# Combine phase reworked: first-residual loads split off and started early, output stores moved to the gpsimd queue, activation table set preloaded by name, expert index load moved on the tensor engine

A Trainium2 kernel in raw Bass, reviewed for correctness before it was run.

## The reference

~~~python
import numpy as np
import jax
import jax.numpy as jnp
def _softmax(x, axis=-1):
    return jax.nn.softmax(x, axis=axis)
def _gelu(x):
    return jax.nn.gelu(x, approximate=True)
def _silu(x):
    return jax.nn.silu(x)
def _sigmoid(x):
    return jax.nn.sigmoid(x)
def _layernorm(x, axis=-1, eps=1e-05):
    m = jnp.mean(x, axis=axis, keepdims=True)
    v = jnp.var(x, axis=axis, keepdims=True)
    return (x - m) / jnp.sqrt(v + eps)
def _scatter_add(tgt, idx, src, axis=0):
    return tgt.at[idx].add(src)
def _segment_sum(src, seg, n):
    return jax.ops.segment_sum(src, seg, n)
kernel_name = 'mk_adj_ffn_d1_adj_r2_215cf8'
def setup_inputs(seed: int=0):
    np.random.seed(seed)
    _w = jnp.asarray
    def _rec_inputs():
        import jax
        import jax.numpy as jnp
        _gk = jax.random.key(seed)
        x = -0.0002928 + 1 * jax.random.normal(jax.random.fold_in(_gk, 1), (64, 128, 128), jnp.float32)
        _a = jax.random.bernoulli(jax.random.fold_in(_gk, 2), 0.0625, (64, 128, 128))
        _a = jnp.logical_or(_a, jnp.swapaxes(_a, -1, -2))
        _a = jnp.logical_or(_a, jnp.eye(128, dtype=bool))
        adj = _a.astype(jnp.int32)
        return (x, adj)
    x, adj = _rec_inputs()
    def _L0_gnn_setup():
        import jax, jax.numpy as jnp
        import numpy as np
        NEG_INF = -1000000000.0
        LEAKY_SLOPE = 0.2
        key = jax.random.key(seed)
        k1, k2, k3, k4 = jax.random.split(key, 4)
        B, N, D_in, D_out = (8, 1024, 128, 128)
        x = jax.random.normal(k1, (B, N, D_in), dtype=jnp.float32)
        adj_matrix = jax.random.randint(k2, (B, N, N), 0, 2, dtype=jnp.int32)
        W = jax.random.normal(k3, (D_out, D_in), dtype=jnp.float32) / np.sqrt(D_in)
        a = jax.random.normal(k4, (1, 2 * D_out), dtype=jnp.float32) / np.sqrt(2 * D_out)
        return {'x': x, 'adj_matrix': adj_matrix, 'W': W, 'a': a}
    _L0_gnn_all = _L0_gnn_setup()
    _L0_gnn_in = {k: v for k, v in _L0_gnn_all.items() if k in ('W', 'a')}
    del _L0_gnn_all
    def _L0_ffn_setup():
        import jax, jax.numpy as jnp
        import numpy as np
        B, S, H, F, E, K = (8, 2048, 128, 256, 16, 2)
        EPS = 1e-05
        key = jax.random.key(seed)
        ks = jax.random.split(key, 9)
        sc = 0.02
        return {'x': jax.random.normal(ks[0], (B, S, H), dtype=jnp.float32), 'gate_w': jax.random.normal(ks[1], (H, E), dtype=jnp.float32) * sc, 'gate_b': jnp.zeros((E,), dtype=jnp.float32), 'w1': jax.random.normal(ks[2], (E, H, F), dtype=jnp.float32) * sc, 'b1': jnp.zeros((E, F), dtype=jnp.float32), 'w2': jax.random.normal(ks[3], (E, F, H), dtype=jnp.float32) * sc, 'b2': jnp.zeros((E, H), dtype=jnp.float32), 'gamma': jnp.ones((H,), dtype=jnp.float32), 'beta': jnp.zeros((H,), dtype=jnp.float32)}
    _L0_ffn_all = _L0_ffn_setup()
    _L0_ffn_in = {k: v for k, v in _L0_ffn_all.items() if k in ('gate_w', 'gate_b', 'w1', 'b1', 'w2', 'b2', 'gamma', 'beta')}
    del _L0_ffn_all
    return {'x': x, 'adj': adj, 'L0_gnn_W': _L0_gnn_in['W'], 'L0_gnn_a': _L0_gnn_in['a'], 'L0_ffn_gate_w': _L0_ffn_in['gate_w'], 'L0_ffn_gate_b': _L0_ffn_in['gate_b'], 'L0_ffn_w1': _L0_ffn_in['w1'], 'L0_ffn_b1': _L0_ffn_in['b1'], 'L0_ffn_w2': _L0_ffn_in['w2'], 'L0_ffn_b2': _L0_ffn_in['b2'], 'L0_ffn_gamma': _L0_ffn_in['gamma'], 'L0_ffn_beta': _L0_ffn_in['beta']}
def reference(x, adj, L0_gnn_W, L0_gnn_a, L0_ffn_gate_w, L0_ffn_gate_b, L0_ffn_w1, L0_ffn_b1, L0_ffn_w2, L0_ffn_b2, L0_ffn_gamma, L0_ffn_beta):
    import jax
    import jax.numpy as jnp
    def _L0_gnn_ref(x, adj_matrix, W, a):
        import jax, jax.numpy as jnp
        import numpy as np
        NEG_INF = -1000000000.0
        LEAKY_SLOPE = 0.2
        h = jnp.einsum('bnd,od->bno', x, W)
        D = h.shape[-1]
        a_left, a_right = (a[0, :D], a[0, D:])
        e = (h @ a_left)[:, :, None] + (h @ a_right)[:, None, :]
        e = jnp.where(e > 0, e, LEAKY_SLOPE * e)
        e = jnp.where(adj_matrix == 0, NEG_INF, e)
        alpha = jax.nn.softmax(e, axis=-1)
        return jnp.einsum('bij,bjd->bid', alpha, h)
    def _L0_ffn_ref(x, gate_w, gate_b, w1, b1, w2, b2, gamma, beta):
        import jax, jax.numpy as jnp
        import numpy as np
        B, S, H, F, E, K = (8, 2048, 128, 256, 16, 2)
        EPS = 1e-05
        gate_logits = x @ gate_w + gate_b
        topk_vals, topk_idx = jax.lax.top_k(gate_logits, K)
        topk_w = jax.nn.softmax(topk_vals, axis=-1)
        h = jax.nn.relu(jnp.einsum('bsh,ehf->bsef', x, w1) + b1)
        expert_out = jnp.einsum('bsef,efh->bseh', h, w2) + b2
        sel = jnp.take_along_axis(expert_out, topk_idx[:, :, :, None], axis=2)
        moe = jnp.sum(topk_w[..., None] * sel, axis=2)
        y = x + moe
        mu = jnp.mean(y, axis=-1, keepdims=True)
        var = jnp.var(y, axis=-1, keepdims=True)
        return (y - mu) / jnp.sqrt(var + EPS) * gamma + beta
    x = x + _L0_gnn_ref(_layernorm(x, axis=-1), adj, L0_gnn_W, L0_gnn_a)
    x = x + _L0_ffn_ref(_layernorm(x, axis=-1), L0_ffn_gate_w, L0_ffn_gate_b, L0_ffn_w1, L0_ffn_b1, L0_ffn_w2, L0_ffn_b2, L0_ffn_gamma, L0_ffn_beta)
    return x
_drawn_inputs = setup_inputs
def setup_inputs(seed=0):
    import zlib
    import numpy as np
    out = dict(_drawn_inputs(seed))
    spreads = {'L0_ffn_gate_b': (0.0, 0.1),
     'L0_ffn_b1': (0.0, 0.8),
     'L0_ffn_b2': (0.0, 0.1),
     'L0_ffn_gamma': (1.0, 0.2),
     'L0_ffn_beta': (0.0, 0.1)}
    factors = {'L0_ffn_w1': 3.696, 'L0_ffn_w2': 2.906}
    for name, (base, spread) in spreads.items():
        noise = np.random.default_rng([zlib.crc32(name.encode()), seed]).standard_normal(out[name].shape)
        drawn = base * np.exp(spread * noise) if base else spread * noise
        out[name] = jnp.asarray(drawn.astype(out[name].dtype))
    for name, factor in factors.items():
        out[name] = (out[name] * factor).astype(out[name].dtype)
    return out
~~~

## The kernel before

This version passed the check below.

Parts that the change does not touch are left out, as marked.

~~~python
from contextlib import ExitStack
import concourse.bass as bass
from concourse import mybir
F32 = mybir.dt.float32
BF16 = mybir.dt.bfloat16
I32 = mybir.dt.int32
U32 = mybir.dt.uint32
ALU = mybir.AluOpType
ACT = mybir.ActivationFunctionType
X = mybir.AxisListType.X
P = 128
G, N, D = 64, 128, 128
E, F, K = 16, 256, 2
FH = F // P
CH = 8
NC = G // CH
ROUNDS = NC // 2
GR = 4
TOK = G * N
T = 2 * P
RW = D + 4
REGION = TOK + T
TILES = 80
SPARE = TILES - TOK * K // T
RING = 4
TROUNDS = TILES // RING
NOWHERE = 1 << 20
SLOPE = 0.2
EPS = 1e-5
FAR = -1e30
WB = F + FH
# ... lines 32 to 41 left out
def wait(eng, sem, value):
    if not (isinstance(value, int) and value <= 0):
        eng.wait_ge(sem, value)
def rounds(eng, n, body):
    body(0, True, False)
    with eng.Fori(1, n - 1) as r:
        body(r, False, False)
    body(n - 1, False, True)
def build(nc, x, adj, W, a, gate_w, gate_b, w1, b1, w2, b2, gamma, beta, out):
    xs_buf = nc.dram_tensor("expert_rows", (E * REGION + SPARE * T, RW), F32, kind="Internal").ap()
    y_buf = nc.dram_tensor("results", (TOK * K, D), F32, kind="Internal").ap()
    x1_buf = nc.dram_tensor("x1_rows", (NC, P, CH * D), F32, kind="Internal").ap()
    u_buf = nc.dram_tensor("u_rows", (NC, P, CH * D), F32, kind="Internal").ap()
    x_v = x.rearrange("(c k) n d -> c n k d", k=CH)
    adj_v = adj.rearrange("(c k) n m -> c n k m", k=CH)
    out_v = out.rearrange("(c k) n d -> c n k d", k=CH)
    x1_v = x1_buf.rearrange("c n (k d) -> c n k d", k=CH)
    u_v = u_buf.rearrange("c n (k d) -> c n k d", k=CH)
    y_v = y_buf.rearrange("(c k n j) d -> c n k (j d)", k=CH, n=N, j=K)
    with ExitStack() as ctx:
        def sb(name, shape, dt=F32):
            return ctx.enter_context(nc.sbuf_tensor(name, shape, dt))
        def sem(name):
            return ctx.enter_context(nc.semaphore(name))
        def sems(names):
            return [sem(n) for n in names.split()]
        bank = [ctx.enter_context(nc.psum_tensor(f"bank{i}", [P, 512], F32)) for i in range(8)]
# ... lines 69 to 78 left out
        FILL = 8
# ... lines 80 to 82 left out
        WT = sb("WT", [P, D])
# ... lines 84 to 93 left out
        iota_t = sb("iota_t", [P, 1])
        xs = [sb(f"xs{i}", [P, CH, D]) for i in range(2)]
        adj_sb = [sb(f"adj{i}", [P, CH, N], I32) for i in range(2)]
        xn = [sb(f"xn{i}", [P, CH, D]) for i in range(2)]
        x1 = [sb(f"x1{i}", [P, CH, D]) for i in range(2)]
        u = [[sb(f"u{i}_{j}", [P, CH, RW]) for j in range(K)] for i in range(2)]
        xT = [sb(f"xT{i}", [P, GR * N]) for i in range(2)]
# ... lines 101 to 132 left out
        skip = sb("skip", [P, E])
        tab_i = sb("tab_i", [2, P], I32)
        tail_i = sb("tail_i", [P, E], I32)
        rows = [sb(f"rows{i}", [P, 2, RW]) for i in range(RING)]
        place = [sb(f"place{i}", [P, 2], U32) for i in range(RING)]
        y_sb = [sb(f"y_sb{i}", [P, 2, D]) for i in range(RING)]
        rowsT = [sb(f"rowsT{i}", [P, T]) for i in range(2)]
        w1t = [sb(f"w1t{i}", [P, WB]) for i in range(2)]
        hid = [[sb(f"hid{i}_{j}", [P, T]) for j in range(FH)] for i in range(2)]
        yt = [sb(f"yt{i}", [P, CH, K * D]) for i in range(2)]
        wt = [sb(f"wt{i}", [P, K * CH]) for i in range(2)]
        x1b = [sb(f"x1b{i}", [P, CH, D]) for i in range(2)]
        scaled = [sb(f"scaled{i}", [P, CH, D]) for i in range(2)]
        (small_in, loaded, ones_set, ident_set, consts, vec_done, pool_done, prep_done, prep_copied,
         pool_turns) = sems(
            "small_in loaded ones_set ident_set consts vec_done pool_done prep_done prep_copied "
            "pool_turns")
        x_in = sems("x_in0 x_in1")
        adj_in = sems("adj_in0 adj_in1")
        (moments1, guess1, scale1, xn_ready, xT_done, xT_ready, h_done, h_ready, mask_ready, z_done,
         y_ready, max_ready, exp_ready, pT_done, pT_ready, pv_done, x1_done, moments2, guess2,
         u_ready, u2_ready, uT_done, uT_ready, gate_done, both_ready, rank_done, gap_ready,
         odds_ready, pos_ready, seen_ready) = sems(
            "moments1 guess1 scale1 xn_ready xT_done xT_ready h_done h_ready mask_ready z_done "
            "y_ready max_ready exp_ready pT_done pT_ready pv_done x1_done moments2 guess2 "
            "u_ready u2_ready uT_done uT_ready gate_done both_ready rank_done gap_ready "
            "odds_ready pos_ready seen_ready")
        ln_done = sems("ln_done0 ln_done1")
        x1_out = sems("x1_out0 x1_out1")
        u_out = sems("u_out0 u_out1")
        sent = sems("sent0 sent1")
        (emptied, count_done, tiles_ready, cum_done, tab_ready, tab_done, tables_ready,
         tails_ready) = sems(
            "emptied count_done tiles_ready cum_done tab_ready tab_done tables_ready tails_ready")
        rows_in = [sem(f"rows_in{i}") for i in range(RING)]
        y_sent = [sem(f"y_sent{i}") for i in range(RING)]
        (rowsT_done, rowsT_ready, place_ready, w1_ready, hid_done, hid_ready, y_done,
         y_added) = sems("rowsT_done rowsT_ready place_ready w1_ready hid_done hid_ready y_done y_added")
        c_moments, c_guess, c_scale, c_normed, c_scaled, c_added, out_ready = sems(
            "c_moments c_guess c_scale c_normed c_scaled c_added out_ready")
        c_in = sems("c_in0 c_in1")
        out_done = sems("out_done0 out_done1")
        SMALL, LOADS, POOL_CONSTS, FILLS = 4, 7, 13, SPARE * 2 // FILL
        block = ctx.enter_context(nc.Block())
        @block.sync
        def _(sp):
            def load_chunk(c, par):
                sp.dma_start(xs[par][:], x_v[c]).then_inc(x_in[par], 16)
                sp.dma_start(adj_sb[par][:], adj_v[c]).then_inc(adj_in[par], 16)
            with nc.allow_non_contiguous_dma(reason="vectors with one element to a partition"):
                sp.dma_start(xs[0][:], x_v[0]).then_inc(x_in[0], 16)
                sp.dma_start(W_sb[:], W).then_inc(small_in, 16)
                sp.dma_start(a_sb[:], a.rearrange("r (k o) -> o (r k)", k=2)).then_inc(small_in, 16)
                sp.dma_start(adj_sb[0][:], adj_v[0]).then_inc(adj_in[0], 16)
                sp.dma_start(gw[:], gate_w).then_inc(small_in, 16)
                sp.dma_start(gb[:], gate_b.rearrange("(o e) -> o e", o=1).to_broadcast([P, E])).then_inc(small_in, 16)
                load_chunk(1, 1)
                w1_v = w1_sb[:].rearrange("p (e f) -> p e f", e=E)
                sp.dma_start(w1_v[:, :, 0:F], w1.rearrange("e h f -> h e f")).then_inc(loaded, 16)
                for j in range(FH):
                    sp.dma_start(w1_v[:, :, F + j], b1[:, j * P:(j + 1) * P].rearrange("e p -> p e")).then_inc(loaded, 16)
                sp.dma_start(w2_sb[:].rearrange("p (e j d) -> p e j d", e=E, j=FH),
                             w2.rearrange("e (j p) d -> p e j d", p=P)).then_inc(loaded, 16)
                sp.dma_start(b2_sb[:].rearrange("p e d -> p (e d)"),
                             b2.rearrange("(o e) d -> o (e d)", o=1).to_broadcast([P, E * D])).then_inc(loaded, 16)
                sp.dma_start(gamma_sb[:], gamma.rearrange("(o d) -> o d", o=1).to_broadcast([P, D])).then_inc(loaded, 16)
                sp.dma_start(beta_sb[:], beta.rearrange("(o d) -> o d", o=1).to_broadcast([P, D])).then_inc(loaded, 16)
            sp.wait_ge(pool_done, POOL_CONSTS)
            for n in range(FILLS):
                at = E * REGION + n * FILL * P
                sp.dma_start(xs_buf[at:at + FILL * P, :].rearrange("(p k) w -> p k w", p=P), empty[:]).then_inc(emptied, 16)
            def attention_io(r, first, last):
                for par in range(2):
                    c = 2 * r + par
                    sp.wait_ge(x1_done, 2 * c + 2)
                    sp.dma_start(x1_v[c], x1[par][:]).then_inc(x1_out[par], 16)
                    if not last:
                        load_chunk(c + 2, par)
                    sp.wait_ge(u_ready, 2 * c + 2)
                    sp.dma_start(u_v[c], u[par][0][:, :, 0:D]).then_inc(u_out[par], 16)
            rounds(sp, ROUNDS, attention_io)
            sp.wait_ge(tails_ready, 1)
            with sp.Fori(0, E) as e:
                start = sp.value_load(tail_i[0:1, bass.ds(e, 1)], min_val=0, max_val=E * REGION - T)
                sp.dma_start(xs_buf[bass.ds(start, T), :].rearrange("(p k) w -> p k w", k=2), empty[:, 0:2, :]).then_inc(emptied, 16)
            sp.wait_ge(tables_ready, 1)
            sp.wait_ge(emptied, 16 * (E + FILLS))
            for par in range(2):
                sp.wait_ge(sent[par], ROUNDS * CH * K * 16)
            def load_rows(i, q):
                row = sp.value_load(tab_i[1:2, bass.ds(i, 1)], min_val=0, max_val=E * REGION + (SPARE - 1) * T)
                sp.dma_start(rows[q][:], xs_buf[bass.ds(row, T), :].rearrange("(p k) w -> p k w", k=2)).then_inc(rows_in[q], 16)
            for q in range(RING):
                load_rows(q, q)
            with sp.Fori(0, TROUNDS - 1) as r:
                for q in range(RING):
                    i = RING * r + q
                    sp.wait_ge(rowsT_done, i + 1)
                    sp.wait_ge(place_ready, i + 1)
                    load_rows(i + RING, q)
            def load_tokens(c, par):
                sp.dma_start(yt[par][:], y_v[c]).then_inc(c_in[par], 16)
                sp.dma_start(x1[par][:], x1_v[c]).then_inc(c_in[par], 16)
                sp.dma_start(u[par][0][:, :, 0:D], u_v[c]).then_inc(c_in[par], 16)
            for q in range(RING):
                sp.wait_ge(y_sent[q], 32 * TROUNDS)
            for par in range(2):
                sp.wait_ge(x1_out[par], 16 * ROUNDS)
                sp.wait_ge(u_out[par], 16 * ROUNDS)
                load_tokens(par, par)
            def combine_io(r, first, last):
                for par in range(2):
                    c = 2 * r + par
                    sp.wait_ge(out_ready, c + 1)
                    sp.dma_start(out_v[c], xs[par][:]).then_inc(out_done[par], 16)
                    if not last:
                        load_tokens(c + 2, par)
            rounds(sp, ROUNDS, combine_io)
            for par in range(2):
                sp.wait_ge(out_done[par], 16 * ROUNDS)
        @block.vector
        def _(dve):
            v = nc.vector
            S = Steps(dve, vec_done)
            def bc(ap, shape):
                return ap.to_broadcast(shape)
            def mean_and_var(w):
                m = nrm[w]
                me, qe, mo, qo = (stat[w][:, :, i] for i in (1, 2, 4, 5))
                s = [S.did(v.tensor_tensor(m[:, 2, :], me, mo, ALU.subtract)),
                     S.did(v.tensor_tensor(m[:, 3, :], qe, qo, ALU.add)),
                     S.did(v.tensor_tensor(m[:, 1, :], me, mo, ALU.add))]
                S.wait(s[0])
                S.did(v.scalar_tensor_tensor(out=m[:, 4, :], in0=m[:, 2, :], scalar=0.25, in1=m[:, 2, :],
                                             op0=ALU.mult, op1=ALU.mult))
                S.wait(s[1])
                S.did(v.tensor_scalar(m[:, 5, :], m[:, 3, :], 1.0 / D, EPS, ALU.mult, ALU.add))
                S.wait(s[2])
                s = S.did(v.tensor_scalar(m[:, 0, :], m[:, 1, :], 0.5, None, ALU.mult))
                S.wait(s - 1)
                return v.tensor_tensor(m[:, 6, :], m[:, 4, :], m[:, 5, :], ALU.add)
            def rstd(w):
                m = nrm[w]
                S.wait(S.did(v.tensor_tensor(m[:, 1, :], m[:, 7, :], m[:, 7, :], ALU.mult)))
                S.wait(S.did(v.tensor_tensor(m[:, 2, :], m[:, 1, :], m[:, 6, :], ALU.mult)))
                S.wait(S.did(v.tensor_scalar(m[:, 3, :], m[:, 2, :], -0.5, 1.5, ALU.mult, ALU.add)))
                S.wait(S.did(v.tensor_tensor(m[:, 9, :], m[:, 3, :], m[:, 7, :], ALU.mult)))
            def offset(w):
                return v.scalar_tensor_tensor(out=nrm[w][:, 10, :], in0=nrm[w][:, 0, :], scalar=-1.0,
                                              in1=nrm[w][:, 9, :], op0=ALU.mult, op1=ALU.mult)
            def make_mask(c, par, r):
                dve.wait_ge(adj_in[par], 16 * (r + 1))
                for g in range(2):
                    v.tensor_scalar(mask[g][:], adj_sb[par][:, g * GR:(g + 1) * GR, :].rearrange("p k n -> p (k n)"),
                                    0.0, FAR, ALU.is_equal, ALU.mult).then_inc(mask_ready, 1)
            def first_stat(par, k):
                return S.did(v.bn_stats(stat[0][:, k, :], xs[par][:, k, :]))
            v.memset(ones_b[:], 1.0).then_inc(ones_set, 1)
            S.did(v.memset(seen[:], 0.0))
# ... lines 292 to 324 left out
            def gate(c, par, fill):
# ... lines 326 to 342 left out
                S.wait(s)
                S.did(v.tensor_copy(wt_all[:, bass.ds(c * (K * CH), CH)], top[:, 7, :]))
                S.did(v.tensor_tensor(wt_all[:, bass.ds(c * (K * CH) + CH, CH)], top[:, 7, :], top[:, 5, :], ALU.mult))
                S.wait(s2)
                for j in range(K):
                    s = S.did(v.tensor_tensor(picked[:, j], oh[:, j], rank[:], ALU.mult))
                s2 = S.did(v.tensor_tensor(seen[:], seen[:], seen_new[:], ALU.add))
                S.wait(s)
                with nc.allow_low_precision(reason="one whole number and zeros, added in float32"):
                    v.tensor_reduce(pos[par][:], picked[:].rearrange("p j k e -> p (j k) e"), X, ALU.add).then_inc(pos_ready, 1)
                S.wait(s2)
                v.tensor_copy(seen_b[:], seen[:]).then_inc(seen_ready, 1)
            def chunk(c, par, r, prev, ahead):
# ... lines 356 to 371 left out
                if ahead:
# ... lines 373 to 377 left out
                    offset(0).then_inc(scale1, 1)
                wait(dve, x1_out[par], 16 * r)
                for g in range(2):
                    dve.wait_ge(pv_done, 2 * c + g + 1)
                    S.wait(S.did(v.reciprocal(rsum[g][:], sums[g][:])))
                    for k in range(GR):
                        ins = v.scalar_tensor_tensor(out=x1[par][:, g * GR + k, :], in0=ps_pv[:, k * D:(k + 1) * D],
                                                     scalar=rsum[g][:, k:k + 1], in1=xs[par][:, g * GR + k, :],
                                                     op0=ALU.mult, op1=ALU.add)
                    ins.then_inc(x1_done, 1)
                for g in range(2):
                    dve.wait_ge(x1_done, 2 * c + g + 1)
                    for k in range(GR):
                        s = S.did(v.bn_stats(stat[1][:, g * GR + k, :], x1[par][:, g * GR + k, :]))
                S.wait(s)
                mean_and_var(1).then_inc(moments2, 1)
                wait(dve, sent[par], CH * K * 16 * r)
                wait(dve, u_out[par], 16 * r)
                for j in range(K):
                    d = u[par][j][:, :, D].bitcast(I32)
# ... lines 398 to 400 left out
                for k in range(CH):
                    ins = v.tensor_scalar(u[par][0][:, k, 0:D], x1[par][:, k, :], nrm[1][:, 0, k:k + 1],
                                          nrm[1][:, 9, k:k + 1], ALU.subtract, ALU.mult)
                    if k % GR == GR - 1:
                        ins.then_inc(u_ready, 1)
            start = [0, 0]
            def attention(r, first, last):
                if not first and not last:
                    S.base, S.n = start[0] + (r - 1) * PER_ROUND, 0
                if last:
                    S.base, S.n = start[0] + (ROUNDS - 2) * PER_ROUND, 0
                for par in range(2):
                    chunk(2 * r + par, par, r, not first or par == 1, not last or par == 0)
                if first:
                    start[0] = S.base + S.n
                elif not last:
                    assert S.n == PER_ROUND, S.n
            PER_ROUND = 126
            rounds(dve, ROUNDS, attention)
            gate(NC - 1, 1, lambda: None)
            dve.wait_ge(loaded, 16 * LOADS)
# ... lines 422 to 438 left out
            dve.wait_ge(tab_done, 1)
            v.tensor_copy(tab_i[:], ps_h[0:2, 0:P]).then_inc(tables_ready, 1)
            dve.wait_ge(tables_ready, 1)
            def expert_of(i):
                return dve.value_load(tab_i[0:1, bass.ds(i, 1)], min_val=0, max_val=E - 1)
            def tile_weights(i, q):
                e = expert_of(i)
                wait(dve, hid_ready, FH * (i - 1))
                v.tensor_scalar(w1t[q % 2][:], w1_sb[:, bass.ds(e * WB, WB)], 1.0, None, ALU.mult).then_inc(w1_ready, 1)
            def tiles(r, first, last):
                for q in range(RING):
                    i = RING * r + q
                    if not (last and q == RING - 1):
                        tile_weights(i + 1, q + 1)
                    e = expert_of(i)
                    wait(dve, y_sent[q], 32 * r)
                    dve.wait_ge(rows_in[q], 16 * (r + 1))
                    v.tensor_copy(place[q][:], rows[q][:, :, D].bitcast(U32)).then_inc(place_ready, 1)
                    dve.wait_ge(y_done, i + 1)
                    v.tensor_tensor(y_sb[q][:], ps_y[q % 2][:, 0:T].rearrange("p (k d) -> p k d", k=2),
                                    bc(b2_sb[:, bass.ds(e, 1), :], [P, 2, D]), ALU.add).then_inc(y_added, 1)
            tile_weights(0, 0)
            rounds(dve, TROUNDS, tiles)
            S.base, S.n = S.base + S.n, 0
            def scale(c, par):
                dve.wait_ge(c_normed, c + 1)
                v.tensor_tensor(scaled[par][:], xn[par][:], bc(gamma_sb[:].unsqueeze(1), [P, CH, D]), ALU.mult).then_inc(c_scaled, 1)
            def combine(r, first, last):
                if not first and not last:
                    S.base, S.n = start[0] + (r - 1) * C_ROUND, 0
                if last:
                    S.base, S.n = start[0] + (ROUNDS - 2) * C_ROUND, 0
                for par in range(2):
                    c = 2 * r + par
                    s = S.did(v.tensor_copy(wt[par][:], wt_all[:, bass.ds(c * (K * CH), K * CH)]))
                    S.wait(s)
                    dve.wait_ge(c_in[par], 48 * (r + 1))
                    acc = u[par][1][:, :, 0:D]
                    for j in range(K):
                        for k in range(CH):
                            if j == 1:
                                S.wait(s + 1 + k)
                            S.did(v.scalar_tensor_tensor(out=acc[:, k, :], in0=yt[par][:, k, j * D:(j + 1) * D],
                                                         scalar=wt[par][:, j * CH + k:j * CH + k + 1],
                                                         in1=u[par][0][:, k, 0:D] if j == 0 else acc[:, k, :],
                                                         op0=ALU.mult, op1=ALU.add))
                    for k in range(CH):
                        S.wait(s + 1 + CH + k)
                        S.did(v.bn_stats(stat[1][:, k, :], acc[:, k, :]))
                    S.wait(S.n)
                    mean_and_var(1).then_inc(c_moments, 1)
                    if not first or par == 1:
                        scale(c - 1, 1 - par)
                    dve.wait_ge(c_guess, c + 1)
                    rstd(1)
                    offset(1).then_inc(c_scale, 1)
                if first:
                    start[0] = S.base + S.n
                elif not last:
                    assert S.n == C_ROUND, S.n
            C_ROUND = 2 * (1 + K * CH + CH + 6 + 4)
            rounds(dve, ROUNDS, combine)
            scale(NC - 1, 1)
        @block.scalar
        def _(act):
            s = nc.scalar
            def guess_of(w, n, done):
                s.activation(nrm[w][:, 8, :], nrm[w][:, 6, :], ACT.Ln).then_inc(ln_done[w], 1)
                act.wait_ge(ln_done[w], n)
                s.activation(nrm[w][:, 7, :], nrm[w][:, 8, :], ACT.Exp, scale=-0.5).then_inc(done, 1)
            def norm_rows(dst, src, w):
                for k in range(CH):
                    ins = s.activation(dst[:, k, :], src[:, k, 0:D], ACT.Identity, bias=nrm[w][:, 10, k:k + 1],
                                       scale=nrm[w][:, 9, k:k + 1])
                return ins
            def norm_chunk(c, par):
                act.wait_ge(moments1, c + 1)
                guess_of(0, c + 1, guess1)
                act.wait_ge(scale1, c + 1)
                norm_rows(xn[par], xs[par], 0).then_inc(xn_ready, 1)
            def turned(c):
                for g in range(2):
                    act.wait_ge(xT_done, 2 * c + g + 1)
                    s.activation(xT[g][:], ps_xT[:], ACT.Copy).then_inc(xT_ready, 1)
            def projected(c, par, g):
                act.wait_ge(h_done, 2 * c + g + 1)
                s.activation(h_sb[par][g][:], ps_h[:], ACT.Copy).then_inc(h_ready, 1)
                act.wait_ge(z_done, 2 * c + g + 1)
                s.activation(z02[g][:], ps_z[g][:], ACT.Copy, scale=SLOPE).then_inc(y_ready, 1)
            def u_turned(c):
                for g in range(2):
                    act.wait_ge(uT_done, 2 * c + g + 1)
                    s.activation(uT[g][:], ps_uT[:], ACT.Copy).then_inc(uT_ready, 1)
            def odds(c):
                act.wait_ge(gap_ready, c + 1)
                s.activation(top[:, 5, :], top[:, 4, :], ACT.Exp).then_inc(odds_ready, 1)
            def chunk(c, par, prev, ahead):
                if prev:
                    u_turned(c - 1)
                for g in range(2):
                    act.wait_ge(max_ready, 2 * c + g + 1)
                    for k in range(GR):
                        ins = s.activation(prob[g][:, k, :], score[g][:, k, :], ACT.Exp, bias=negmax[g][:, k:k + 1],
                                           accum_out=sums[g][:, k:k + 1])
                    ins.then_inc(exp_ready, 1)
                for g in range(2):
                    act.wait_ge(pT_done, 2 * c + g + 1)
                    s.activation(pT[g][:], ps_pT[:], ACT.Copy).then_inc(pT_ready, 1)
                    if prev and g == 0:
                        odds(c - 1)
                if ahead:
                    norm_chunk(c + 1, 1 - par)
                    turned(c + 1)
                    projected(c + 1, 1 - par, 0)
                act.wait_ge(moments2, c + 1)
                guess_of(1, c + 1, guess2)
                if ahead:
                    projected(c + 1, 1 - par, 1)
                act.wait_ge(u_ready, 2 * c + 2)
                s.activation(u[par][1][:, :, 0:D], u[par][0][:, :, 0:D], ACT.Copy).then_inc(u2_ready, 1)
            s.preload_act_table(ACT.Ln)
            norm_chunk(0, 0)
            turned(0)
            for g in range(2):
                projected(0, 0, g)
            def attention(r, first, last):
                for par in range(2):
                    chunk(2 * r + par, par, not first or par == 1, not last or par == 0)
            rounds(act, ROUNDS, attention)
            u_turned(NC - 1)
            odds(NC - 1)
            def evacuate(i, q):
                act.wait_ge(rowsT_done, i + 1)
                s.activation(rowsT[q % 2][:], ps_rT[q % 2][:, 0:T], ACT.Copy).then_inc(rowsT_ready, 1)
            def tiles(r, first, last):
                for q in range(RING):
                    i = RING * r + q
                    for j in range(FH):
                        act.wait_ge(hid_done, FH * i + j + 1)
                        s.activation(hid[q % 2][j][:], ps_hid[j][:, 0:T], ACT.Relu,
                                     bias=w1t[q % 2][:, F + j:F + j + 1]).then_inc(hid_ready, 1)
                    if not (last and q == RING - 1):
                        evacuate(i + 1, q + 1)
            evacuate(0, 0)
            rounds(act, TROUNDS, tiles)
            def combine(r, first, last):
                for par in range(2):
                    c = 2 * r + par
                    act.wait_ge(c_moments, c + 1)
                    guess_of(1, NC + c + 1, c_guess)
                    act.wait_ge(c_scale, c + 1)
                    norm_rows(xn[par], u[par][1], 1).then_inc(c_normed, 1)
            rounds(act, ROUNDS, combine)
        @block.tensor
        def _(pe):
            t = nc.tensor
            def mm(out_, lhsT, rhs, start=True, stop=True):
# ... lines 596 to 652 left out
            def ranks(c):
# ... lines 654 to 660 left out
                mm(ps_gate[:, w:2 * w], ones_b[:], seen_b[:].unsqueeze(1).to_broadcast([P, CH, E]),
                   False, True).then_inc(rank_done, 1)
            def attention(r, first, last):
                for par in range(2):
                    c = 2 * r + par
                    prev = not first or par == 1
                    if prev:
                        logits(c - 1, 1 - par)
                    turn_probs(c, 0)
                    if prev:
                        ranks(c - 1)
                    turn_probs(c, 1)
                    for g in range(2):
                        aggregate(c, par, g)
                    if not last or par == 0:
                        project(c + 1, 1 - par)
            project(0, 0)
            rounds(pe, ROUNDS, attention)
            logits(NC - 1, 1)
            ranks(NC - 1)
            pe.wait_ge(seen_ready, NC)
            mm(ps_gate[:, 0:E], ones_b[:], seen_b[:])
            mm(ps_h[0:E, 0:P], seen_b[:], ones_b[:]).then_inc(count_done, 1)
            pe.wait_ge(tiles_ready, 1)
            mm(ps_h[:, 0:3 * E], tiles_b[:], cum48[:]).then_inc(cum_done, 1)
            pe.wait_ge(tab_ready, 1)
            t.transpose(ps_h[0:2, 0:P], tab[:, 0:2], ident[:]).then_inc(tab_done, 1)
            pe.wait_ge(tables_ready, 1)
            def turn_rows(i, q, r):
                pe.wait_ge(rows_in[q % RING], 16 * (r + 1))
                wait(pe, rowsT_ready, i - 1)
                for k in range(2):
                    ins = t.transpose(ps_rT[q % 2][:, k * P:(k + 1) * P], rows[q % RING][:, k, 0:D], ident[:])
                ins.then_inc(rowsT_done, 1)
            def tiles(r, first, last):
                for q in range(RING):
                    i = RING * r + q
                    e = pe.value_load(tab_i[0:1, bass.ds(i, 1)], min_val=0, max_val=E - 1)
                    pe.wait_ge(rowsT_ready, i + 1)
                    pe.wait_ge(w1_ready, i + 1)
                    wait(pe, hid_ready, FH * i)
                    for j in range(FH):
                        mm(ps_hid[j][:, 0:T], w1t[q % 2][:, j * P:(j + 1) * P], rowsT[q % 2][:]).then_inc(hid_done, 1)
                    if not (last and q == RING - 1):
                        turn_rows(i + 1, q + 1, r + (q + 1) // RING)
                    wait(pe, y_added, i - 1)
                    for j in range(FH):
                        pe.wait_ge(hid_ready, FH * i + j + 1)
                        for k in range(2):
                            ins = mm(ps_y[q % 2][:, k * D:(k + 1) * D], hid[q % 2][j][:, k * P:(k + 1) * P],
                                     w2_sb[:, bass.ds(e * (FH * D) + j * D, D)], j + k == 0, j + k == FH)
                    ins.then_inc(y_done, 1)
            turn_rows(0, 0, 0)
            rounds(pe, TROUNDS, tiles)
        @block.gpsimd
        def _(pool):
            p = nc.gpsimd
            S = Steps(pool, pool_done)
            S.wait(S.did(p.memset(ident[:], 1.0)))
            p.affine_select(ident[:], ident[:], pattern=[[-1, P]], compare_op=ALU.is_equal, fill=0.0, base=0,
                            channel_multiplier=1).then_inc(ident_set, 1)
            S.did(p.memset(cum48[:], 1.0))
            for par in range(2):
                for j in range(K):
                    p.memset(u[par][j][:, :, D:RW], 0.0)
            p.memset(empty[:], 0.0)
            S.wait(S.did(p.memset(before_b[:], 1.0)))
            S.did(p.affine_select(before_b[:], before_b[:], pattern=[[1, P]], compare_op=ALU.is_gt, fill=0.0, base=0,
                                  channel_multiplier=-1))
            for n, op in enumerate((ALU.is_ge, ALU.is_gt, ALU.is_equal)):
                S.did(p.affine_select(cum48[:, n * E:(n + 1) * E], cum48[:, n * E:(n + 1) * E], pattern=[[1, E]],
                                      compare_op=op, fill=0.0, base=0, channel_multiplier=-1))
            S.did(p.iota(iota_e[:], pattern=[[1, E]], base=0, channel_multiplier=0, allow_small_or_imprecise_dtypes=True))
            S.did(p.iota(region[:], pattern=[[REGION, E]], base=0, channel_multiplier=0, allow_small_or_imprecise_dtypes=True))
            S.did(p.iota(iota_t[:], pattern=[[0, 1]], base=0, channel_multiplier=1, allow_small_or_imprecise_dtypes=True))
            for par in range(2):
                for j in range(K):
                    ins = p.iota(u[par][j][:, :, D].bitcast(I32), pattern=[[N * K, CH]],
                                 base=par * CH * N * K + j - 2 * CH * N * K, channel_multiplier=K)
            S.did(ins)
            S.did(p.iota(empty[:, :, D].bitcast(I32), pattern=[[0, FILL]], base=NOWHERE, channel_multiplier=0))
            S.did(p.memset(empty[:, :, D + 1:], 0.0))
            def send(r, first, last):
                for par in range(2):
                    pool.wait_ge(pos_ready, 2 * r + par + 1)
                    pool.wait_ge(u2_ready, 2 * r + par + 1)
                    pool.sem_inc(pool_turns, 1)
                    for j in range(K):
                        for k in range(CH):
                            p.indirect_dma_start(xs_buf, bass.IndirectOffsetOnAxis(ap=pos[par][:, j * CH + k:j * CH + k + 1], axis=0),
                                                 u[par][j][:, k, :], None).then_inc(sent[par], 16)
            rounds(pool, ROUNDS, send)
            def send_results(r, first, last):
                for q in range(RING):
                    pool.wait_ge(y_added, RING * r + q + 1)
                    pool.sem_inc(pool_turns, 1)
                    for k in range(2):
                        p.indirect_dma_start(y_buf, bass.IndirectOffsetOnAxis(ap=place[q][:, k:k + 1], axis=0),
                                             y_sb[q][:, k, :], None, bounds_check=TOK * K - 1,
                                             oob_is_err=False).then_inc(y_sent[q], 16)
            rounds(pool, TROUNDS, send_results)
            def combine(r, first, last):
                for par in range(2):
                    c = 2 * r + par
                    pool.wait_ge(c_in[par], 48 * (r + 1))
                    p.tensor_tensor(x1b[par][:], x1[par][:], beta_sb[:].unsqueeze(1).to_broadcast([P, CH, D]),
                                    ALU.add).then_inc(c_added, 1)
                    pool.wait_ge(c_scaled, c + 1)
                    wait(pool, out_done[par], 16 * r)
                    pool.wait_ge(c_added, c + 1)
                    p.tensor_tensor(xs[par][:], scaled[par][:], x1b[par][:], ALU.add).then_inc(out_ready, 1)
            rounds(pool, ROUNDS, combine)
_INS = ["x", "adj", "L0_gnn_W", "L0_gnn_a", "L0_ffn_gate_w", "L0_ffn_gate_b", "L0_ffn_w1", "L0_ffn_b1", "L0_ffn_w2",
        "L0_ffn_b2", "L0_ffn_gamma", "L0_ffn_beta"]
def kernel(**inputs):
    import numpy as _np
    import concourse.bacc as _bacc
    from concourse import mybir as _mybir
    from concourse.bass_utils import run_bass_kernel_spmd as _run
    nc = _bacc.Bacc("TRN2", target_bir_lowering=False, num_devices=1)
    arrays, args = {}, []
    for name in _INS:
        arr = _np.ascontiguousarray(inputs[name])
        arrays[f"in_{name}"] = arr
        args.append(nc.dram_tensor(f"in_{name}", arr.shape, _mybir.dt.from_np(arr.dtype), kind="ExternalInput").ap())
    out = nc.dram_tensor("out_0", (G, N, D), _mybir.dt.float32, kind="ExternalOutput").ap()
    build(nc, *args, out)
    r = _run(nc, [arrays], core_ids=[0])
    return r.results[0]["out_0"]
~~~

## The change

The combine phase should start sooner and stall less. The `x1` chunks get their own semaphore pair, and the first two are fetched before the expert results are complete. The results and `u` for chunk c+2 are fetched as soon as the moments of chunk c exist, instead of after its output. The output store moves to the gpsimd queue behind the add that produces it. One activation table set holding both Ln and Exp is preloaded, and the tensor engine reads the expert number only when the second matmul needs it.

~~~diff
--- before.py
+++ after.py
@@ -170,8 +170,9 @@
          y_added) = sems("rowsT_done rowsT_ready place_ready w1_ready hid_done hid_ready y_done y_added")
         c_moments, c_guess, c_scale, c_normed, c_scaled, c_added, out_ready = sems(
             "c_moments c_guess c_scale c_normed c_scaled c_added out_ready")
         c_in = sems("c_in0 c_in1")
+        x1_in = sems("x1_in0 x1_in1")
         out_done = sems("out_done0 out_done1")
         SMALL, LOADS, POOL_CONSTS, FILLS = 4, 7, 13, SPARE * 2 // FILL
         block = ctx.enter_context(nc.Block())
         @block.sync
@@ -229,28 +230,28 @@
                     i = RING * r + q
                     sp.wait_ge(rowsT_done, i + 1)
                     sp.wait_ge(place_ready, i + 1)
                     load_rows(i + RING, q)
-            def load_tokens(c, par):
+            def load_results(c, par):
                 sp.dma_start(yt[par][:], y_v[c]).then_inc(c_in[par], 16)
-                sp.dma_start(x1[par][:], x1_v[c]).then_inc(c_in[par], 16)
                 sp.dma_start(u[par][0][:, :, 0:D], u_v[c]).then_inc(c_in[par], 16)
+            def load_x1(c, par):
+                sp.dma_start(x1[par][:], x1_v[c]).then_inc(x1_in[par], 16)
+            for par in range(2):
+                sp.wait_ge(x1_out[par], 16 * ROUNDS)
+                sp.wait_ge(u_out[par], 16 * ROUNDS)
+                load_x1(par, par)
             for q in range(RING):
                 sp.wait_ge(y_sent[q], 32 * TROUNDS)
             for par in range(2):
-                sp.wait_ge(x1_out[par], 16 * ROUNDS)
-                sp.wait_ge(u_out[par], 16 * ROUNDS)
-                load_tokens(par, par)
-            def combine_io(r, first, last):
+                load_results(par, par)
+            with sp.Fori(0, ROUNDS - 1) as r:
                 for par in range(2):
                     c = 2 * r + par
-                    sp.wait_ge(out_ready, c + 1)
-                    sp.dma_start(out_v[c], xs[par][:]).then_inc(out_done[par], 16)
-                    if not last:
-                        load_tokens(c + 2, par)
-            rounds(sp, ROUNDS, combine_io)
-            for par in range(2):
-                sp.wait_ge(out_done[par], 16 * ROUNDS)
+                    sp.wait_ge(c_added, c + 1)
+                    load_x1(c + 2, par)
+                    sp.wait_ge(c_moments, c + 1)
+                    load_results(c + 2, par)
         @block.vector
         def _(dve):
             v = nc.vector
             S = Steps(dve, vec_done)
@@ -471,9 +472,9 @@
                 for par in range(2):
                     c = 2 * r + par
                     s = S.did(v.tensor_copy(wt[par][:], wt_all[:, bass.ds(c * (K * CH), K * CH)]))
                     S.wait(s)
-                    dve.wait_ge(c_in[par], 48 * (r + 1))
+                    dve.wait_ge(c_in[par], 32 * (r + 1))
                     acc = u[par][1][:, :, 0:D]
                     for j in range(K):
                         for k in range(CH):
                             if j == 1:
@@ -555,9 +556,9 @@
                 if ahead:
                     projected(c + 1, 1 - par, 1)
                 act.wait_ge(u_ready, 2 * c + 2)
                 s.activation(u[par][1][:, :, 0:D], u[par][0][:, :, 0:D], ACT.Copy).then_inc(u2_ready, 1)
-            s.preload_act_table(ACT.Ln)
+            s.preload_act_table_set("natural_log_exp_and_others")
             norm_chunk(0, 0)
             turned(0)
             for g in range(2):
                 projected(0, 0, g)
@@ -694,16 +695,16 @@
                 ins.then_inc(rowsT_done, 1)
             def tiles(r, first, last):
                 for q in range(RING):
                     i = RING * r + q
-                    e = pe.value_load(tab_i[0:1, bass.ds(i, 1)], min_val=0, max_val=E - 1)
                     pe.wait_ge(rowsT_ready, i + 1)
                     pe.wait_ge(w1_ready, i + 1)
                     wait(pe, hid_ready, FH * i)
                     for j in range(FH):
                         mm(ps_hid[j][:, 0:T], w1t[q % 2][:, j * P:(j + 1) * P], rowsT[q % 2][:]).then_inc(hid_done, 1)
                     if not (last and q == RING - 1):
                         turn_rows(i + 1, q + 1, r + (q + 1) // RING)
+                    e = pe.value_load(tab_i[0:1, bass.ds(i, 1)], min_val=0, max_val=E - 1)
                     wait(pe, y_added, i - 1)
                     for j in range(FH):
                         pe.wait_ge(hid_ready, FH * i + j + 1)
                         for k in range(2):
@@ -761,16 +762,21 @@
             rounds(pool, TROUNDS, send_results)
             def combine(r, first, last):
                 for par in range(2):
                     c = 2 * r + par
-                    pool.wait_ge(c_in[par], 48 * (r + 1))
+                    pool.wait_ge(x1_in[par], 16 * (r + 1))
                     p.tensor_tensor(x1b[par][:], x1[par][:], beta_sb[:].unsqueeze(1).to_broadcast([P, CH, D]),
                                     ALU.add).then_inc(c_added, 1)
-                    pool.wait_ge(c_scaled, c + 1)
                     wait(pool, out_done[par], 16 * r)
                     pool.wait_ge(c_added, c + 1)
+                    pool.wait_ge(c_scaled, c + 1)
                     p.tensor_tensor(xs[par][:], scaled[par][:], x1b[par][:], ALU.add).then_inc(out_ready, 1)
+                    pool.wait_ge(out_ready, c + 1)
+                    pool.sem_inc(pool_turns, 1)
+                    pool.dma_start(out_v[c], xs[par][:]).then_inc(out_done[par], 16)
             rounds(pool, ROUNDS, combine)
+            for par in range(2):
+                pool.wait_ge(out_done[par], 16 * ROUNDS)
 _INS = ["x", "adj", "L0_gnn_W", "L0_gnn_a", "L0_ffn_gate_w", "L0_ffn_gate_b", "L0_ffn_w1", "L0_ffn_b1", "L0_ffn_w2",
         "L0_ffn_b2", "L0_ffn_gamma", "L0_ffn_beta"]
 def kernel(**inputs):
     import numpy as _np
~~~

## The check

The check is the build for the chip, then a run in the instruction-level simulator with its race detector on. The run must end, and the outputs must be finite and agree with the reference within bounds. The ways it can end:

A. it passes
B. a data race: two accesses to the same memory (SBUF, PSUM or DRAM) that nothing orders, a PSUM bank conflict among them
C. a semaphore race: a wait that different increments can meet, or an increment or clear that is not ordered with a wait and can change what the wait sees
D. deadlock or hang: instructions wait on each other for ever, whether the build finds the cycle, the simulator stops, or the run times out
E. NaN or inf turns up in an output or on the way
F. wrong values: finite, but they differ from the reference by more than the check allows
G. a read of memory that was never written or still holds another tile's data, or an access out of bounds
H. the build refuses the kernel: no space, an operand or instruction that the hardware rules do not allow, or a check of the builder such as low-precision accumulation
I. the chip stops the program with an error

## The review, before the run

Here NC = 8, ROUNDS = 4, and the combine buffers alternate on `par`, except `stat[1]` and `nrm[1]`, which every chunk uses. The main effect of the change is that no one outside gpsimd waits on `out_ready` any more. Each ordering that used to pass through it has to be found again.

**x1[par].** The early `load_x1(par, par)` overwrites the tile after `x1_out` and `u_out` are complete. SP also waited `u_ready` up to 2c+2 in `attention_io`, so the DVE reads are finished. In the loop, `sp.wait_ge(c_added, c + 1)` covers the only combine reader. `x1_in` gets 16 per trip against a wait of `16 * (r + 1)`, and the next load follows that wait. Safe.

**yt[par], u[par][0].** DVE is the only combine reader. `c_moments` is raised after `S.wait(S.n)`, so loading after `c_moments >= c + 1` is ordered. `c_in` gets 2 × 16 per trip against `32 * (r + 1)`, and the next increments follow the wait. The first loads still follow the `y_sent` waits, and the `sent` waits came earlier on SP. Safe.

**u[par][1] (acc), xn, nrm.** These pass between DVE and ACT through `c_normed`, `c_guess` and `c_scale`, which are unchanged. Safe.

**x1b, xs.** Gpsimd waits `out_ready` for itself before the store. `out_done[par]` at `16 * r` guards the rewrite of `xs`. The final `out_done` waits are now on gpsimd and count 16 × 4. `beta_sb` is ordered through `y_added`, because DVE waited `loaded` first. Safe.

**scaled[par].** DVE writes it in `scale(c)`; gpsimd reads it in `p.tensor_tensor(xs[par][:], scaled[par][:], x1b[par][:], ALU.add)`. `scale` waits only `c_normed`, so a rewrite two chunks later needs some other edge from that gpsimd read.
- Before the change, `load_tokens(c + 2)` came after `out_ready >= c + 1`, so the `c_in` wait for chunk c+2 carried the edge.
- Now `load_results(c + 2)` follows only `c_added >= c + 1` and `c_moments >= c + 1`. In gpsimd's order `c_added` for chunk c comes before that chunk's read of `scaled`.
- For most chunks the edge survives by one chunk of delay. `scale(c + 2)` runs inside DVE's chunk c+3, after `c_in` for c+3. That load needed `c_added >= c + 2`, which follows gpsimd's wait on `out_ready >= c + 1`. For example, `scale(6)` runs in chunk 7, whose load needed `c_added >= 6`, so gpsimd's chunk 4 read of `scaled[0]` is complete.
- The last one, `scale(NC - 1, 1)`, runs after the loop with no further `c_in` wait. It rewrites `scaled[1]`, last read by gpsimd in chunk 5. DVE's newest knowledge of gpsimd is `c_added >= 6`, meaning chunk 5's `x1b` add. The read of `scaled[1]` comes after that add.
- SP's loop ends at c = 5 and never waits for `c_added >= 7`. ACT waits for nothing from gpsimd in this phase, so `c_normed` adds nothing.

The chunk 7 write and the chunk 5 read are therefore unordered. By time, gpsimd is probably long finished, so values should be right. A detector that follows semaphore edges should still report it.

**Deadlock.** Gpsimd at chunk c waits `c_scaled >= c + 1`. That needs DVE's chunk c+1, hence SP's step c-1, hence `c_added >= c`, which is already raised. The final `scale(7)` needs no further load. No cycle.

**Other edits.** The `value_load` on the tensor engine still precedes its only use in `w2_sb` and follows `tables_ready`. The ScalarE page of the Trainium skill lists `natural_log_exp_and_others` as holding Exp and Ln, with cheap functions in every set. Only the builder's acceptance of `preload_act_table_set` is unproven. The gpsimd store is a plain fp32 copy of a shape SP already stored. Numerics are unchanged.

The place to trust least is the reuse of `scaled[1]` by the trailing `scale(NC - 1, 1)`.

A 18%, B 70%, C 3%, D 2%, E 1%, F 1%, G 1%, H 4%, I 0%.

Forecast: B

## The result

The version failed with a data race.

~~~text
RaceCondition: Single-core race (core 0)
WRITE(scaled1) without proper synchronization with prior op READ(scaled1) which is Pool instruction #332, but this WRITE is only synchronized with Pool instructions through #331.
Prior Instruction I-4743 :  PL TensorTensor wait:S[c_scaled]>=R[Pool_tmp_4739] out=[dt.float32@xs1_set:[[1024, 128], [1, 1024]]] in=[dt.float32@scaled1_set:[[1024, 128], [1, 1024]], dt.float32@x1b1_set:[[1024, 128], [1, 1024]]] op=AluOpType.add  update:S[out_ready]++1
Current Instruction I-2545 : DVE TensorTensor wait:S[c_normed]>=8 out=[dt.float32@scaled1_set:[[1024, 128], [1, 1024]]] in=[dt.float32@xn1_set:[[1024, 128], [1, 1024]], dt.float32@gamma_sb_set:[[128, 128], [0, 8], [1, 128]]] op=AluOpType.mult  update:S[c_scaled]++1
~~~

## The repair

A later version passed the same check. Against the failing version:

~~~diff
--- before.py
+++ after.py
@@ -457,18 +457,19 @@
                     v.tensor_copy(place[q][:], rows[q][:, :, D].bitcast(U32)).then_inc(place_ready, 1)
                     dve.wait_ge(y_done, i + 1)
                     v.tensor_tensor(y_sb[q][:], ps_y[q % 2][:, 0:T].rearrange("p (k d) -> p k d", k=2),
                                     bc(b2_sb[:, bass.ds(e, 1), :], [P, 2, D]), ALU.add).then_inc(y_added, 1)
             tile_weights(0, 0)
             rounds(dve, TROUNDS, tiles)
             S.base, S.n = S.base + S.n, 0
             def scale(c, par):
                 dve.wait_ge(c_normed, c + 1)
+                wait(dve, out_ready, c - 1)
                 v.tensor_tensor(scaled[par][:], xn[par][:], bc(gamma_sb[:].unsqueeze(1), [P, CH, D]), ALU.mult).then_inc(c_scaled, 1)
             def combine(r, first, last):
                 if not first and not last:
                     S.base, S.n = start[0] + (r - 1) * C_ROUND, 0
                 if last:
                     S.base, S.n = start[0] + (ROUNDS - 2) * C_ROUND, 0
                 for par in range(2):
                     c = 2 * r + par
                     s = S.did(v.tensor_copy(wt[par][:], wt_all[:, bass.ds(c * (K * CH), K * CH)]))
~~~

## Why

The fault is a lost ordering on `scaled[1]`, and it shows only at the last use of that buffer.

`scaled[par]` is written by the vector engine in `scale(c, par)`. Gpsimd reads it in `p.tensor_tensor(xs[par][:], scaled[par][:], x1b[par][:], ALU.add).then_inc(out_ready, 1)`. There are two buffers, so `scale(c)` overwrites what gpsimd read for chunk c-2. In the failing version `scale` waits only for `c_normed`. That says the activation engine has produced `xn`, and nothing about gpsimd beyond what the vector engine already knows. The free-buffer edge had to arrive indirectly.

Before the change it arrived through the loads. SP executed `sp.wait_ge(out_ready, c + 1)` and only then `load_tokens(c + 2, par)`. When the vector engine saw `c_in` for chunk c+2, gpsimd's read of `scaled` for chunk c was therefore complete. For chunk 7 the load followed `out_ready >= 6`, which is chunk 5's read.

The change moved the output store to gpsimd and put `load_results(c + 2, par)` behind `sp.wait_ge(c_added, c + 1)` and `sp.wait_ge(c_moments, c + 1)`. `c_added` is raised by the `x1b` add, which gpsimd issues before the read of `scaled` in the same chunk. The edge became one gpsimd step too short.

Counted over the chunks:
- `scale(c)` is called inside the vector engine's chunk c+1, after that chunk's `c_in` wait. The load for chunk c+1 needed `c_added >= c`, which is chunk c-1's `x1b` add.
- Gpsimd issues that add after its own `pool.wait_ge(out_ready, c + 1)` for chunk c-2. For c = 2 to 6 the read in chunk c-2 is therefore ordered.
- `scale(NC - 1, 1)` comes after `rounds(dve, ROUNDS, combine)`, with no later `c_in` wait. The newest gpsimd event the vector engine has is `c_added >= 6`, chunk 5's `x1b` add. Chunk 5's read of `scaled[1]` comes after it.

The tool's message agrees. The current instruction is a vector `TensorTensor` with `wait:S[c_normed]>=8`, which is `scale(7, 1)`. The prior one is the gpsimd add that reads `scaled1` and raises `out_ready`. Its `c_scaled` wait uses a register, so it is in the loop body (r = 1 or 2), and by the count above it is the r = 2, par = 1 trip, chunk 5. The write is synchronized through #331 and the read is #332, a shortfall of exactly one.

The repair is one line in `scale`: `wait(dve, out_ready, c - 1)`. `out_ready` rises once per chunk in order, so `c - 1` increments mean that chunks 0 to c-2 have been read. For `scale(7)` it asks for 6, which chunk 5's add supplies on completion. `scale(0)` is skipped by the helper, and `scale(1)` asks for 0, so neither blocks. No cycle arises: gpsimd's add in chunk c-2 needs `c_scaled >= c - 1`, raised by `scale(c - 2)`, which the vector engine issues earlier.

This is a cure, since it adds the missing wait on the reader itself. For chunks 2 to 6 it repeats an ordering that already held, but it no longer depends on the load schedule. The later version keeps the split loads, the gpsimd store, the table preload and the moved `value_load`, so none of these needed changing.

Not settled: whether in simulated time the write really overtook the read, and which instruction the tool counts as #331. That #331 is chunk 5's `x1b` add fits the count but is not printed.

## On a chip

Yes, it could do harm if gpsimd fell far enough behind: chunk 7's values would land in `scaled[1]` before chunk 5's add had read them, and chunk 5's output would be wrong with no error. This rests on the code and on the architecture page of the Trainium skill, which says engines run independently and unsynchronized access to the same memory is a real hazard; how likely that lag is has not been run.

## The review in hindsight

The review named the fault exactly and chose the right letter. The step that decided it was asking, for each buffer, what replaced the removed `out_ready` wait, and then not stopping when the steady state turned out to be covered. It showed that `scale(6)` still had its edge through the next chunk's load, and then took the trailing call separately: "The last one, `scale(NC - 1, 1)`, runs after the loop with no further `c_in` wait."

It also gave the newest event the vector engine knew, `c_added >= 6`, and placed the read after it. That fits the one-step shortfall the tool reports. Its remark that gpsimd is "probably long finished" is an estimate no run above confirms, but the forecast did not lean on it.

## What to carry to other kernels

When a wait is removed or replaced by an earlier event, list every buffer whose reuse was ordered through it, including buffers the edited lines do not name. Check the semaphore's position in the reader's program order: an increment one instruction before the read does not cover the read. In a software-pipelined loop, work out the trailing call after the loop separately, because an edge that reaches each trip through the next trip's loads is missing there. A direct wait on the reader's own semaphore at the rewrite, as in the repair, does not depend on the load schedule; check that the read itself raises that semaphore, that the count names the right trip, and that the new wait closes no cycle.
